# A change to a kernel

A Trainium2 kernel in raw Bass. Each change is traced through the code before it is run; then its result is given, and at the end why.

## The inputs

From the reference program:

~~~python
kernel_name = 'mk_xattn_ffn_d1_seqx_r4_6466b8'
~~~

The reference program's inputs, by name, type and shape:

~~~text
x: float32 [16, 128, 512]
ctx_2048: float32 [16, 128, 512]
L0_xattn_Wq: float32 [512, 512]
L0_xattn_Wk: float32 [128, 512]
L0_xattn_Wv: float32 [128, 512]
L0_xattn_Wfc: float32 [512, 512]
L0_xattn_bfc: float32 [512]
L0_ffn_w_gating: float32 [2, 512, 2048]
L0_ffn_w_linear: float32 [2048, 512]
~~~

## The kernel

This version passes the check below. Parts that the changes do not touch are left out, as marked.

~~~python
from contextlib import ExitStack
import concourse.bass as bass
from concourse import mybir
F32 = mybir.dt.float32
F32R = mybir.dt.float32r
F16 = mybir.dt.float16
BF16 = mybir.dt.bfloat16
FP8 = mybir.dt.float8e4
ALU = mybir.AluOpType
ACT = mybir.ActivationFunctionType
AX_X = mybir.AxisListType.X
AX_XY = mybir.AxisListType.XY
P = 128
D = 512
KT = D // P
BATCHES = 16
SEQ = 128
NB = 2
TOK = NB * SEQ
NP = BATCHES // NB
RING = 4 * NB
HEADS, GROUPS, HD = 32, 8, 16
HPG = HEADS // GROUPS
PAIRS = GROUPS // 2
HIDDEN = 2048
HT = HIDDEN // P
EPS = 1e-5
FP8_MAX = 240.0
QUARTER = HD ** -0.5
TILES = NB * GROUPS
LAG = 3
PBUF = LAG + 1
P32BUF = 3
VPARTS = 3
VW = VPARTS * HD + 1
UHEADS = 2 * HPG
USES = HEADS // UHEADS
SUMS = NB * USES
CHUNK = 1024
MAX_ROWS = 2
SROWS = 96
SBANKS = 2 * HPG
UH = 2
UNITS = HT // UH
W_KV, W_Q, W_FC, W_GATE, W_LIN = 0, 1, 3, 5, 5 + HT
CHUNKS = W_LIN + HT // 2
STAGES = 3
W_PLACE = ["q0", "q1", "q2", "st0", "st1", "st2", "x4", "x6", "l0", "g0", "g1", "l1"]
W_FREE = len(W_PLACE)
W_PLACE += ["st0", "st1", "st2", "l0", "g0", "g1", "st0", "st1", "l1"]
W_PLACE += ["st2", "x6", "st0", "st1", "st2", "st0", "st1", "st2"]
W_DVE = [7, 8, 9, 17, 18, 19, 20, 21, 22]
LIMIT_OF = {c: 1 + (n >= 3) + (n >= 7) for n, c in enumerate(W_DVE)}
W_AHEAD = 2
W_CLAMPED = [c for c in range(W_GATE, CHUNKS) if c not in W_DVE]
CLAMP_SLOTS = ((10,), ())
DVE_SLOTS = ((3, 6, 9), (4, 5, 7, 8, 14, 16))
CLAMPS_UP = (tuple(range(6)), (0, 1, 2, 4, 5, 6))
W_LOADS = (((), range(12, 18), (), range(18, 21)), ((), range(21, 26), range(26, CHUNKS), ()))
W_PARTS = (1, 1, 1, 1, 1)
WARM = 28
SLOTS = TILES + LAG + 1
S_MAX = 3
S_K = {True: (0, 1), False: (0, 1)}
S_V = {True: (1, 2), False: (2, 3)}
S_X = {True: (3, 4), False: (5, 6)}
S_Q = {True: tuple(range(5, 13)), False: tuple(range(8, 16))}
M_UNIT = {True: 2, False: 5}
S_EARLY = {True: {n: 1 for n in range(13, 20)}, False: {15: 1, 16: 1, 17: 1, 18: 2}}
M_EARLY = {True: {n: 1 for n in range(14, 20)}, False: {16: 1, 17: 1, 18: 1}}
EARLY_BANK = ("G1", "T0", "T1")
BIAS_SLOT = (5, 8)
S_NORM = 0
CTX_UNIT = (0, 1, UNITS - 3)
CHAIN_E = dict(turn=0, project=(4, 5, 6, 7), residual=8, rstd=8, norm=9, turn2=13)
CHAIN_0 = dict(turn=-2, project=(-2,) * KT, residual=2, rstd=2, norm=8, turn2=11)
CHAIN_LAST = dict(turn=13, project=(15, 16, 17, 18), residual=20, rstd=19, norm=-2, turn2=-1)
def down_slots(p):
    return [(0, NB * (p - 2)), (GROUPS + 1, NB * (p - 2) + 1)] if p >= 2 else []
def chain_in_e(b):
    return b % NB == 1 and b < BATCHES - 1
def score_range(p, k):
    return range(SBANKS - 1 + k, SBANKS + k + (k == UNITS - 1)) if p == 0 else range(2 * k, 2 * k + 2)
def up_chain(p):
    return NB * p + (p == NP - 1)
def chains(p):
    got = ([(CHAIN_0, 0)] if p == 1 else []) + ([(CHAIN_E, NB * p - 1)] if p else [])
    return got + ([(CHAIN_LAST, BATCHES - 2)] if p == NP - 1 else [])
def early_bank(q, i, s):
    return EARLY_BANK[s] if q >= 2 and i == 0 and s < len(EARLY_BANK) else None
def bank_sequence():
    seq = [(("X", 0, 0), "G0"), (("X", 0, 1), "G1"), (("K", 0), "A0"), (("V", 0), "A1"),
           (("Q", 0, 0), "T0"), (("Q", 0, 1), "T1")]
    seq += [(("S", 0, 0, s), name) for s, name in enumerate(("O0", "O1", "A0", "A1", "G0", "G1", "O0", "O1"))]
    seq += [(("M", 0, 0), "T0")]
    seq += [(("S", 0, 1, s), name) for s, name in enumerate(("A0", "A1", "G0", "G1", "A0", "A1", "G0", "G1"))]
    keys = []
    for p in range(NP):
# ... lines 99 to 102 left out
        if q < NP:
            keys += [("X", q, 0), ("X", q, 1), ("Q", q, 0), ("Q", q, 1)]
            keys += [("S", q, i, s) for i in range(NB) for s in range(SBANKS) if not early_bank(q, i, s)]
    seq += [(key, f"A{n % 2}") for n, key in enumerate(keys)]
    at, last, in_front = {}, {}, {}
    for key, name in seq:
# ... lines 109 to 112 left out
BANK_AT, BANK_USER = bank_sequence()
def xattn_ffn_kernel(nc, x_d, ctx_d, w_d, bfc_d, out_d):
    ctx = ExitStack()
    with ctx:
        def sb(name, shape, dt):
            return ctx.enter_context(nc.sbuf_tensor(name, shape, dt))
        def sem(name):
            return ctx.enter_context(nc.semaphore(name))
# ... lines 121 to 125 left out
        with nc.sbuf_tensor("raw_l", [P, 2, CHUNK], F32) as raw_l:
# ... lines 127 to 142 left out
        with nc.sbuf_tensor("act8_last", [P, HT, NB, SEQ], FP8) as act8_last:
            pass
        kmask = sb("kmask", [P, PAIRS, 2, TOK], F32R)
        with nc.sbuf_tensor("raw", [P, PAIRS, CHUNK], F32) as raw:
# ... lines 147 to 163 left out
        with nc.sbuf_tensor("raw_g", [P, 2, CHUNK], F32) as raw_g:
# ... lines 165 to 173 left out
        bn2 = sb("bn2", [P, NB, 6], F32)
        mv2 = sb("mv2", [P, NB, 2], F32)
        var2 = sb("var2", [P, NB], F32)
        rstd2 = sb("rstd2", [P, NB], F32)
        bank = [ctx.enter_context(nc.psum_tensor(f"bank{i}", [P, D], F32)) for i in range(8)]
        A, T, O, G = bank[0:2], bank[2:4], bank[4:6], bank[6:8]
        bank_named = {f"{name}{n}": pair[n] for name, pair in (("A", A), ("T", T), ("O", O), ("G", G)) for n in range(2)}
        up_bank = [(G[0], G[1]), (O[0], O[1])]
        x_in = [sem(f"x_in{r}") for r in range(RING)]
        c_in = sem("c_in")
        w_in = {name: sem(f"w_in_{name}") for name in dict.fromkeys(W_PLACE)}
        b_in = sem("b_in")
        k_masked, k_stacked, k_masked_first = sem("k_masked"), sem("k_stacked"), sem("k_masked_first")
        q_stacked = [sem(f"q_stacked{h}") for h in range(PAIRS)]
        m_stacked = [sem(f"m_stacked{i}") for i in range(NB)]
        stored = [sem(f"stored{r}") for r in range(RING)]
        parity_ok, filled, consts, sel_in, zeroed, ident8_ok = (
            sem("parity_ok"), sem("filled"), sem("consts"), sem("sel_in"), sem("zeroed"), sem("ident8_ok"))
        w_hi, w_clamp, w_cast, w_conv = sem("w_hi"), sem("w_clamp"), sem("w_cast"), sem("w_conv")
        w_lo = [sem(f"w_lo{c}") for c in range(W_GATE)]
        wk_lo = sem("wk_lo")
        limit_ok = sem("limit_ok")
        c_hi, c_lo = sem("c_hi"), sem("c_lo")
        stat1, mv1_ok, var1_ok, rstd1_ok, xn_ok = (
            sem("stat1"), sem("mv1_ok"), sem("var1_ok"), sem("rstd1_ok"), sem("xn_ok"))
        xT_done, xT_hi, xT_lo = sem("xT_done"), sem("xT_hi"), sem("xT_lo")
        k_done, k_hi, k_lo = sem("k_done"), sem("k_hi"), sem("k_lo")
        v_done, v_half, v_sum, v_hi, v_rest, v_mid, v_ok = (
            sem("v_done"), sem("v_half"), sem("v_sum"), sem("v_hi"), sem("v_rest"), sem("v_mid"), sem("v_ok"))
        q_done, q_hi, q_lo = sem("q_done"), sem("q_hi"), sem("q_lo")
        xb_ok = sem("xb_ok")
        s_done, max_ok, mT_done, mrow_ok = sem("s_done"), sem("max_ok"), sem("mT_done"), sem("mrow_ok")
        st_done, p32_ok, phi_ok, plo_ok = sem("st_done"), sem("p32_ok"), sem("phi_ok"), sem("plo_ok")
        pv_done, orec_ok, osum_ok, ao_ok = sem("pv_done"), sem("orec_ok"), sem("osum_ok"), sem("ao_ok")
        aoT_done, aoT_hi, aoT_lo, fc_done = sem("aoT_done"), sem("aoT_hi"), sem("aoT_lo"), sem("fc_done")
        x1_ok, stat2, mv2_ok, var2_ok, rstd2_ok, xn2_ok, x2T_done, x2T_ok, root1_ok, root2_ok = (
            sem("x1_ok"), sem("stat2"), sem("mv2_ok"), sem("var2_ok"), sem("rstd2_ok"), sem("xn2_ok"),
            sem("x2T_done"), sem("x2T_ok"), sem("root1_ok"), sem("root2_ok"))
        gate_done, ff_done, ff_ok, gelu_ok, prod_ok, act_ok = (
            sem("gate_done"), sem("ff_done"), sem("ff_ok"), sem("gelu_ok"), sem("prod_ok"), sem("act_ok"))
        lin_done, out_ok = sem("lin_done"), sem("out_ok")
        def tok(i):
            return slice(i * SEQ, (i + 1) * SEQ)
        def act_tile(r):
            return act8_last if r == NP - 1 else act8
        def chunk_place(c):
            name = W_PLACE[c]
            if name[0] == "s":
                return stage[:, int(name[2]), :]
            if name[0] in "qlg":
                return {"q": raw, "l": raw_l, "g": raw_g}[name[0]][:, int(name[1]), :]
            r = int(name[1])
            return xr[:, r:r + 2, :].rearrange("p b n -> p (b n)")
        def chunk_fp8(c):
            if c < W_LIN:
                return wgate8[:, c - W_GATE, :, :, :].rearrange("p k a n -> p (k a n)")
            h = 2 * (c - W_LIN)
            return wlin8[:, h:h + 2, :].rearrange("p h n -> p (h n)")
        def chunk_in(c):
            return w_in[W_PLACE[c]], 16 * W_PLACE[:c + 1].count(W_PLACE[c])
        def chunk_free(c):
            if c < W_GATE:
                return w_lo[c], W_PARTS[c]
            return (w_cast, W_CLAMPED.index(c) + 1) if c in W_CLAMPED else (w_conv, W_DVE.index(c) + 1)
        def last_of(name):
            return max(c for c in range(CHUNKS) if W_PLACE[c] == name)
        def bank_free(key):
            kind, q = key[0], key[1]
# ... lines 242 to 249 left out
            if kind == "S":
                return max_ok, TILES * q + SBANKS * key[2] + key[3] + 1
            return mrow_ok, NB * q + key[2] + 1
        def bank_of(*key):
            if key[0] == "S" and early_bank(*key[1:]):
                return bank_named[early_bank(*key[1:])]
            return bank_named[BANK_AT[key]]
        def m_bank(q, i):
            return T[1] if q and i == 0 else bank_of("M", q, i)
        def early_done(q, name):
            return TILES * q + EARLY_BANK.index(name) + 1
        def project_source(q, part):
            if q == 0:
                return ks[:, 1, :, :, :].rearrange("p (u h) a n -> p u (h a) n", u=2)[:, part, :, :]
            return cx[:, part, :, :]
        def chain_banks(b):
            if b == 0:
                return (G[0], G[0], G[0])
            if b == BATCHES - 2:
                return (A[0], A[1], A[0])
            return (G[1], G[1], G[1]) if chain_in_e(b) else (T[0], T[1], T[0])
        def lin_bank(b):
            if b >= BATCHES - 2 * NB:
                return A[b % 2]
            return G[0]
        def root1(i):
            return G[1][:, i:i + 1]
        def root2(b):
            return chain_banks(b)[1][:, NB:NB + 1]
        block = ctx.enter_context(nc.Block())
        @block.sync
        def _(sp):
            def load_chunk(c):
                before = [e for e in range(c) if W_PLACE[e] == W_PLACE[c]]
                if before:
                    sp.wait_ge(*chunk_free(before[-1]))
                sp.dma_start(chunk_place(c), w_d[c]).then_inc(chunk_in(c)[0], 16)
            def load_x(q):
                for b in (NB * q, NB * q + 1):
                    r = b % RING
                    if b >= RING:
                        sp.wait_ge(stored[r], 16 * (b // RING))
                    elif f"x{r - r % 2}" in W_PLACE:
                        sp.wait_ge(*chunk_free(last_of(f"x{r - r % 2}")))
                    sp.dma_start(xr[:, r, :], x_d[b]).then_inc(x_in[r], 16)
            def load_ctx(q):
                if q:
                    sp.wait_ge(c_lo, 2 * q)
                sp.dma_start(cin[:, :, :], ctx_d[q]).then_inc(c_in, 16)
            def mask_k(q):
                sp.wait_ge(k_hi, 2 * (q + 1))
                sp.wait_ge(s_done, TILES * q)
                for hp in range(PAIRS):
                    rows = slice(32 * hp, 32 * hp + 32)
                    sp.dma_start(kmask[rows, hp, :, :].bitcast(F32), khl[rows, 0, :, :].bitcast(F32)).then_inc(k_masked, 16)
            def stack_k(q, hp):
                if hp == 0:
                    sp.wait_ge(k_lo, 2 * (q + 1))
                    if q >= 2:
                        sp.wait_ge(st_done, TILES * (q - 1))
                for slot, part in enumerate((0, 0, 1)):
                    sp.dma_start(ks[32 * slot:32 * slot + 32, q % 2, hp, :, :].bitcast(F32),
                                 khl[32 * hp:32 * hp + 32, part, :, :].bitcast(F32)).then_inc(k_stacked, 16)
            def stack_q(q, hp):
                if hp == (0 if q else PAIRS // 2):
                    sp.wait_ge(q_lo, 2 * (q + 1))
                    if q:
                        sp.wait_ge(st_done, TILES * q)
                    else:
                        for c in range(W_KV, W_FC):
# ... lines 320 to 325 left out
            def stack_max(q, i):
                sp.wait_ge(mrow_ok, NB * q + i + 1)
                n = PAIRS * HPG
                sp.dma_start(qs[SROWS:SROWS + MAX_ROWS, :, :, tok(i)].rearrange("r a j k -> r (a j) k").bitcast(F32),
                             mrow[0:MAX_ROWS * n, i, :].bitcast(F32)).then_inc(m_stacked[i], 16)
            def store(b):
                sp.wait_ge(out_ok, b + 1)
                sp.dma_start(out_d[b], xr[:, b % RING, :]).then_inc(stored[b % RING], 16)
# ... lines 334 to 387 left out
        def _(pe):
            def three(out, a, b, first, last):
                pe.matmul(out, a[1], b[0], start=first, stop=False)
                pe.matmul(out, a[0], b[1], start=False, stop=False)
                return pe.matmul(out, a[0], b[0], start=False, stop=last)
            def take_bank(*key):
                if BANK_USER[key]:
                    pe.wait_ge(*bank_free(BANK_USER[key]))
            def warm_up():
                pe.wait_ge(consts, 1)
                for _ in range(WARM):
                    pe.transpose(O[1][:, 0:P], ident[:, :], ident[:, :])
            def project_k(q, lo, hi):
                if lo == 0:
                    if q == 0:
                        pe.wait_ge(wk_lo, 1)
                    pe.wait_ge(c_lo, 2 * (q + 1))
                    take_bank("K", q)
                for k in range(lo, hi):
                    mm = three(bank_of("K", q)[:, 0:TOK], [wk[:, p, k, :] for p in range(2)],
                               [cx[:, p, k, :] for p in range(2)], k == 0, k == KT - 1)
                if hi == KT:
                    mm.then_inc(k_done, 1)
            def project_v(q, b):
                if b == 0:
                    if q == 0:
                        pe.wait_ge(*chunk_free(W_KV))
                    take_bank("V", q)
                out = bank_of("V", q)[:, 2 * P * b:2 * P * b + 2 * P]
                for k in range(KT):
                    for part in (1, 0):
                        mm = pe.matmul(out, cx[:, part, k, tok(b)], wv[:, k, :, :].rearrange("p a n -> p (a n)"),
                                       start=k == 0 and part == 1, stop=k == KT - 1 and part == 0)
                if b == NB - 1:
                    mm.then_inc(v_done, 1)
            def turn_x(q, i):
                if q == 0 and i == 0:
                    pe.wait_ge(consts, 1)
                pe.wait_ge(xn_ok, NB * q + i + 1)
                take_bank("X", q, i)
                for k in range(KT):
                    mm = pe.transpose(bank_of("X", q, i)[:, k * P:(k + 1) * P], xn[:, i, k * P:(k + 1) * P], ident[:, :])
                mm.then_inc(xT_done, 1)
# ... lines 431 to 444 left out
            def scores(q, i, s):
# ... lines 446 to 451 left out
                if name == "G1":
                    pe.wait_ge(*((x2T_ok, NB * (q - 1)) if q >= 2 else (max_ok, TILES)))
                elif name:
                    pe.wait_ge(phi_ok, TILES * q - 1 + int(name[1]))
                else:
                    take_bank("S", q, i, s)
                pe.matmul(bank_of("S", q, i, s)[:, :], cq[:, 0, j, tok(i)], kmask[:, 2 * half:2 * half + 2, :, tok(i)],
                          start=True, stop=True).then_inc(s_done, 1)
            def turn_max(q, i):
                pe.wait_ge(max_ok, TILES * q + SBANKS * (i + 1))
                if i or q == 0:
                    take_bank("M", q, i)
                elif q >= 2:
                    pe.wait_ge(x1_ok, NB * (q - 1) + 1)
                pe.transpose(m_bank(q, i)[:, 0:P], mneg[:, i, :].bitcast(F32), ident[:, :]).then_inc(mT_done, 1)
            def scores_t(p, n):
# ... lines 468 to 476 left out
                if n >= 2:
                    pe.wait_ge(phi_ok, TILES * p + n - 1)
                elif p >= 2:
                    if n == 0:
                        pe.wait_ge(x2T_ok, NB * (p - 1) + 1)
                    else:
                        pe.wait_ge(x1_ok, NB * (p - 1) + 1)
# ... lines 484 to 486 left out
            def weigh_values(p, n):
# ... lines 488 to 491 left out
                if n % 2 == 0:
# ... lines 493 to 497 left out
                    elif p:
                        pe.wait_ge(ao_ok, SUMS * p - 1 + m)
                pe.wait_ge(plo_ok, TILES * p + n + 1)
                for j in range(HPG):
                    c = (HPG * (n % 2) + j) * VW
# ... lines 503 to 508 left out
            def turn_out(b):
# ... lines 510 to 512 left out
                elif b and not chain_in_e(b):
                    pe.wait_ge(phi_ok, TILES * (p + 1) - 1)
                    if p + 1 < NP:
                        pe.wait_ge(max_ok, early_done(p + 1, "T0"))
                elif b >= NB:
                    pe.wait_ge(ff_ok, UNITS * p - 1)
# ... lines 519 to 522 left out
            def project_out(b, lo, hi):
                if lo == 0:
# ... lines 525 to 529 left out
                    elif b and not chain_in_e(b):
                        pe.wait_ge(phi_ok, TILES * (b // NB + 1))
                        if b // NB + 1 < NP:
                            pe.wait_ge(max_ok, early_done(b // NB + 1, "T1"))
                    if chain_in_e(b) and b < BATCHES - NB - 1:
                        pe.wait_ge(xn_ok, b + 1 + 2 * NB)
# ... lines 536 to 541 left out
            def turn_x2(b):
                if b == 0:
                    pe.wait_ge(ident8_ok, 1)
                if b == 0 or chain_in_e(b):
                    pe.wait_ge(x1_ok, b + 1)
                pe.wait_ge(xn2_ok, b + 1)
                for k in range(KT):
                    mm = pe.matmul(chain_banks(b)[2][:, k * P:(k + 1) * P], xn2[:, k * P:(k + 1) * P], ident8[:, :],
                                   start=True, stop=True)
                mm.then_inc(x2T_done, 1)
            def up(r, v, part):
                u = UNITS * r + v
                out = up_bank[u % 2][part]
                if part == 0:
# ... lines 556 to 558 left out
                    if v == 0:
                        pe.wait_ge(x2T_ok, NB * (r + 1))
                if v >= 2 or r == NP - 1:
                    pe.wait_ge(ff_ok if part else gelu_ok, u - 1)
                elif v == 1:
                    pe.wait_ge(ao_ok, SUMS * (r + 2) - 1 + part)
                else:
                    if r and not part:
                        pe.wait_ge(out_ok, NB * r)
                    if part and r + 2 < NP:
                        pe.wait_ge(max_ok, early_done(r + 2, "G1"))
                pair = slice(NB * (r % 2), NB * (r % 2) + NB)
                for h in range(UH):
# ... lines 572 to 575 left out
            def down(b, lo, hi):
                if lo == 0:
                    if b >= BATCHES - NB:
                        pe.wait_ge(out_ok, b - 1)
                    elif b >= BATCHES - 2 * NB:
                        pe.wait_ge(*((x1_ok if b % NB else x2T_ok), BATCHES - 1))
                    elif b % NB:
                        pe.wait_ge(out_ok, b)
# ... lines 584 to 682 left out
        def _(act):
            def weight_hi(c, pairs):
                act.wait_ge(*chunk_in(c))
                for dst, src in pairs:
                    ins = act.copy(dst, src)
                ins.then_inc(w_hi, 1)
            def square_hi(c, w, h):
                weight_hi(c, [(w[:, 0, 2 * h:2 * h + 2, :], chunk_place(c).rearrange("p (k n) -> p k n", k=2))])
            def chunk_cast(c):
                act.wait_ge(w_clamp, W_CLAMPED.index(c) + 1)
                if c == W_LIN:
                    for name in ("l0", "l1"):
                        act.wait_ge(*chunk_free(last_of(name)))
                act.activation(chunk_fp8(c), chunk_place(c), ACT.Copy, saturate=False).then_inc(w_cast, 1)
            def context_hi(q, h):
                if h == 0:
                    act.wait_ge(c_in, 16 * (q + 1))
                    if q == 1:
                        act.wait_ge(v_done, 1)
                    elif q:
                        act.wait_ge(q_done, 2 * q)
                act.copy(cx[:, 0, 2 * h:2 * h + 2, :], cin[:, 2 * h:2 * h + 2, :]).then_inc(c_hi, 1)
            def keys_hi(q):
                if q == 0:
                    act.wait_ge(parity_ok, 1)
                act.wait_ge(k_done, q + 1)
                if q:
                    act.wait_ge(k_stacked, 16 * 3 * PAIRS * q)
                if q >= 2:
                    act.wait_ge(k_masked, 16 * PAIRS * (q - 1))
                for a in range(2):
                    act.activation(khl[:, 0, a, :], bank_of("K", q)[:, 0:TOK], ACT.Identity,
                                   scale=parity[:, a:a + 1]).then_inc(k_hi, 1)
            def values_half(q):
                act.wait_ge(v_done, q + 1)
                act.copy(vhalf[:, :, :], bank_of("V", q)[:, :].rearrange("p (b a n) -> p b a n", b=NB, a=2)[:, :, 1, :]).then_inc(v_half, 1)
            def values_hi(q):
                act.wait_ge(v_sum, q + 1)
                act.copy(vt[:, q % 2, :, :, 0:HD], vsum[:, :, :].rearrange("p b (g d) -> p b g d", g=GROUPS)).then_inc(v_hi, 1)
            def values_mid(q):
                act.wait_ge(v_rest, q + 1)
                act.copy(vt[:, q % 2, :, :, HD:2 * HD],
                         vrest[:, :, :].rearrange("p b (g d) -> p b g d", g=GROUPS)).then_inc(v_mid, 1)
            def xT_high(q, i):
                act.wait_ge(xT_done, NB * q + i + 1)
                act.copy(project_source(q, 0)[:, :, tok(i)], bank_of("X", q, i)[:, :].rearrange("p (k n) -> p k n", k=KT)).then_inc(xT_hi, 1)
            def queries_hi(q, h):
                if q and h == 0:
                    for hp in range(PAIRS):
                        act.wait_ge(q_stacked[hp], 16 * 3 * q)
                act.wait_ge(q_done, 2 * q + h + 1)
                act.copy(cq[:, 0, 2 * h:2 * h + 2, :],
                         bank_of("Q", q, h)[:, :].rearrange("p (j n) -> p j n", j=2)).then_inc(q_hi, 1)
            def max_rows(q, i):
                act.wait_ge(mT_done, NB * q + i + 1)
                if q:
                    act.wait_ge(m_stacked[i], 16 * q)
                act.copy(mrow[:, i, :], m_bank(q, i)[0:32, 0:P]).then_inc(mrow_ok, 1)
            def weights(p, n):
                e = TILES * p + n
                act.wait_ge(st_done, e + 1)
                if e >= P32BUF:
                    act.wait_ge(plo_ok, e - P32BUF + 1)
                act.activation(p32[:, e % P32BUF, :], T[n % 2][:, :], ACT.Exp, scale=QUARTER).then_inc(p32_ok, 1)
                if e >= PBUF:
                    act.wait_ge(pv_done, e - PBUF + 1)
                act.activation(phi[:, e % PBUF, :], T[n % 2][:, :], ACT.Exp, scale=QUARTER).then_inc(phi_ok, 1)
            def out_hi(b):
                act.wait_ge(aoT_done, b + 1)
                if b:
                    act.wait_ge(fc_done, b)
                act.copy(aoT[:, 0, :, :], chain_banks(b)[0][:, :].rearrange("p (k n) -> p k n", k=KT)).then_inc(aoT_hi, 1)
            def x2_out(b):
                act.wait_ge(x2T_done, b + 1)
                if b >= 2 * NB:
                    act.wait_ge(ff_done, UNITS * (b // NB - 1))
                act.activation(x2T[:, b % (2 * NB), :, :], chain_banks(b)[2][:, :].rearrange("p (k n) -> p k n", k=KT), ACT.Copy,
                               saturate=False).then_inc(x2T_ok, 1)
            def gate_out(u):
                act.wait_ge(gate_done, u + 1)
                if u >= 2:
                    act.wait_ge(prod_ok, u - 1)
                act.activation(gate[:, u % 2, :], up_bank[u % 2][0][:, :], ACT.Gelu_apprx_tanh).then_inc(gelu_ok, 1)
            def ff_out(u):
                act.wait_ge(ff_done, u + 1)
                act.copy(ff[:, u % 2, :], up_bank[u % 2][1][:, :]).then_inc(ff_ok, 1)
            def gelu_table():
                act.activation(spare[:, :], parity[:, 0:1], ACT.Gelu_apprx_tanh)
            def exp_table():
                act.activation(spare[:, :], parity[:, 0:1], ACT.Exp)
            def select_rows(b):
                if b == 0:
                    act.wait_ge(consts, 1)
                sel = max_sel[SROWS:P, :, 0:1].rearrange("p (o a) n -> p o a n", o=1)
                act.copy(ks[SROWS:P, b, :, :, :], sel.broadcast_to([P - SROWS, PAIRS, 2, TOK])).then_inc(sel_in, 1)
            def identity_fp8():
                act.activation(ident8[:, :], ident[:, :], ACT.Copy, saturate=False).then_inc(ident8_ok, 1)
            def mask_first():
                act.wait_ge(zeroed, 1)
                act.wait_ge(k_hi, 2)
                for hp in range(PAIRS):
                    rows = slice(32 * hp, 32 * hp + 32)
                    ins = act.copy(kmask[rows, hp, :, :], khl[rows, 0, :, :].bitcast(F32))
                ins.then_inc(k_masked_first, 1)
            def stack_max_first(q):
                n = MAX_ROWS * PAIRS * HPG
                act.wait_ge(mrow_ok, NB * q + 1)
                act.dma_start(qs[SROWS:SROWS + MAX_ROWS, :, :, tok(0)].rearrange("r a j k -> r (a j) k").bitcast(F32),
                              mrow[0:n, 0, :].bitcast(F32)).then_inc(m_stacked[0], 16)
            def stack_first(hp):
                if hp == 0:
                    act.wait_ge(q_lo, 2)
                    act.wait_ge(wk_lo, 1)
                    for c in range(W_KV, W_FC):
                        act.wait_ge(*chunk_free(c))
                for slot, part in enumerate((0, 1, 0)):
                    act.dma_start(qs[32 * slot:32 * slot + 32, hp, :, :].bitcast(F32),
                                  cq[32 * hp:32 * hp + 32, part, :, :].bitcast(F32)).then_inc(q_stacked[hp], 16)
# ... lines 801 to 831 left out
            for p in range(NP):
                first, last, q = p == 0, p == NP - 1, p + 1
                for n in range(SLOTS):
# ... lines 835 to 843 left out
                    for chain, b in chains(p):
                        if n == chain["turn"]:
                            out_hi(b)
                        if n == chain["turn2"]:
                            x2_out(b)
                    if q < NP:
# ... lines 850 to 860 left out
                        for h in range(2):
                            if n == S_Q[first][4 * h + 3]:
                                queries_hi(q, h)
                    if p and n == TILES - 1:
                        gelu_table()
                c_b = up_chain(p)
                for k in range(UNITS):
# ... lines 868 to 882 left out
                    if p < 2 and k - 1 in CLAMPS_UP[p]:
                        chunk_cast(clamped.pop(0))
                    if q + 1 < NP and 0 <= k - CTX_UNIT[min(p, 2)] < 2:
                        context_hi(q + 1, k - CTX_UNIT[min(p, 2)])
                if p and q < NP:
                    exp_table()
            for u in range(UNITS * (NP - 1), UNITS * NP):
                gate_out(u)
                ff_out(u)
        @block.vector
        def _(dve):
            def low(dst, src, high):
                return dve.tensor_tensor(dst, src, high.bitcast(F32), ALU.subtract)
            def weight_lo(c, triples):
                dve.wait_ge(w_hi, c + 1)
                for dst, src, high in triples:
                    ins = low(dst, src, high)
                ins.then_inc(w_lo[c], 1)
            def square_lo(c, w, h):
                rows = slice(2 * h, 2 * h + 2)
                weight_lo(c, [(w[:, 1, rows, :], chunk_place(c).rearrange("p (k n) -> p k n", k=2), w[:, 0, rows, :])])
            def low_limit():
                dve.memset(G[0][:, 4:5], -FP8_MAX).then_inc(limit_ok, 1)
            def chunk(c):
                dve.wait_ge(*chunk_in(c))
                dve.wait_ge(limit_ok, LIMIT_OF[c])
                dve.scalar_tensor_tensor(chunk_fp8(c), chunk_place(c), FP8_MAX, G[0][:, 4:5].broadcast_to([P, CHUNK]),
                                         ALU.min, ALU.max, saturate=False).then_inc(w_conv, 1)
            def norm_stats(q):
                for i in range(NB):
                    b = NB * q + i
                    dve.wait_ge(x_in[b % RING], 16 * (b // RING + 1))
                    dve.bn_stats(bn1[:, i, :], xr[:, b % RING, :]).then_inc(stat1, 1)
                for i in range(NB):
                    dve.wait_ge(stat1, NB * q + i + 1)
                    dve.bn_aggr(mv1[:, i, :], bn1[:, i, :]).then_inc(mv1_ok, 1)
                dve.wait_ge(mv1_ok, NB * (q + 1))
                dve.tensor_scalar(var1[:, :], mv1[:, :, 1], EPS, None, ALU.add).then_inc(var1_ok, 1)
            def norm_apply(q, i):
                dve.wait_ge(rstd1_ok, q + 1)
                if q:
                    dve.wait_ge(xT_done, NB * (q - 1) + i + 1)
                x0 = xr[:, (NB * q + i) % RING, :]
                if q == 0:
                    dve.tensor_scalar(xn[:, i, :], x0, mv1[:, i, 0:1], rstd1[:, i:i + 1],
                                      ALU.subtract, ALU.mult).then_inc(xn_ok, 1)
                else:
                    if i == 0:
                        dve.wait_ge(*((aoT_lo, NB * (q - 1)) if q >= 2 else (max_ok, TILES)))
                        dve.tensor_copy(G[1][:, 0:NB], rstd1[:, :]).then_inc(root1_ok, 1)
                        dve.wait_ge(root1_ok, q)
                    dve.scalar_tensor_tensor(xn[:, i, :], x0, mv1[:, i, 0:1], root1(i).broadcast_to([P, D]),
                                             ALU.subtract, ALU.mult).then_inc(xn_ok, 1)
            def context_low(q, h):
                rows = slice(2 * h, 2 * h + 2)
                dve.wait_ge(c_hi, 2 * q + h + 1)
                low(cx[:, 1, rows, :], cin[:, rows, :], cx[:, 0, rows, :]).then_inc(c_lo, 1)
            def keys_lo(q):
                dve.wait_ge(k_hi, 2 * (q + 1))
                for a in range(2):
                    dve.scalar_tensor_tensor(khl[:, 1, a, :], bank_of("K", q)[:, 0:TOK], parity[:, a:a + 1],
                                             khl[:, 0, a, :].bitcast(F32), ALU.mult, ALU.subtract).then_inc(k_lo, 1)
            def values_sum(q):
                dve.wait_ge(v_half, q + 1)
                dve.tensor_tensor(vsum[:, :, :], bank_of("V", q)[:, :].rearrange("p (b a n) -> p b a n", b=NB, a=2)[:, :, 0, :],
                                  vhalf[:, :, :], ALU.add).then_inc(v_sum, 1)
            def xT_low(q, i):
                dve.wait_ge(xT_hi, NB * q + i + 1)
                low(project_source(q, 1)[:, :, tok(i)], bank_of("X", q, i)[:, :].rearrange("p (k n) -> p k n", k=KT),
                    project_source(q, 0)[:, :, tok(i)]).then_inc(xT_lo, 1)
            def queries_lo(q, h):
                dve.wait_ge(q_hi, 2 * q + h + 1)
                rows = slice(2 * h, 2 * h + 2)
                low(cq[:, 1, rows, :], bank_of("Q", q, h)[:, :].rearrange("p (j n) -> p j n", j=2),
                    cq[:, 0, rows, :]).then_inc(q_lo, 1)
            def maxima(q, i, s):
                j, half = divmod(s, 2)
                dve.wait_ge(s_done, TILES * q + SBANKS * i + s + 1)
                if q and s == 0:
                    dve.wait_ge(mT_done, NB * (q - 1) + i + 1)
                dst = mneg[:, i, 0:HEADS].rearrange("p (a r j) -> p a r j", a=2, r=PAIRS)
                dve.tensor_reduce(dst[:, :, 2 * half:2 * half + 2, j].rearrange("p a r -> p r a"),
                                  bank_of("S", q, i, s)[:, :].rearrange("p (r a k) -> p r a k", r=2, a=2),
                                  AX_X, ALU.max, negate=True).then_inc(max_ok, 1)
            def orec(b):
                return O[b][:, UHEADS * VW:UHEADS * VW + UHEADS].rearrange("p (h o) -> p h o", o=1)
            def sums(p, m):
                b = m % 2
                o = O[b][:, 0:UHEADS * VW].rearrange("p (h c) -> p h c", h=UHEADS)
                dve.wait_ge(pv_done, TILES * p + 2 * m + 2)
                dve.reciprocal(orec(b), o[:, :, VW - 1:VW]).then_inc(orec_ok, 1)
                dve.wait_ge(orec_ok, SUMS * p + m + 1)
                dve.tensor_reduce(osum[:, b, :].rearrange("p (h d) -> p h d", h=UHEADS),
                                  o[:, :, 0:VPARTS * HD].rearrange("p h (a d) -> p h d a", a=VPARTS),
                                  AX_X, ALU.add).then_inc(osum_ok, 1)
            def divide(p, m):
                i, u = divmod(m, USES)
                b = m % 2
                if u == 0 and p:
                    dve.wait_ge(aoT_done, NB * (p - 1) + i + 1)
                dve.wait_ge(osum_ok, SUMS * p + m + 1)
                dve.tensor_tensor(ao[:, i, u * P:(u + 1) * P].rearrange("p (h d) -> p h d", h=UHEADS),
                                  osum[:, b, :].rearrange("p (h d) -> p h d", h=UHEADS),
                                  orec(b).broadcast_to([P, UHEADS, HD]),
                                  ALU.mult).then_inc(ao_ok, 1)
            def out_lo(b):
                dve.wait_ge(aoT_hi, b + 1)
                low(aoT[:, 1, :, :], chain_banks(b)[0][:, :].rearrange("p (k n) -> p k n", k=KT), aoT[:, 0, :, :]).then_inc(aoT_lo, 1)
            def residual(b):
                i = b % NB
                x1 = xr[:, b % RING, :]
                dve.wait_ge(xb_ok, b + 1)
                dve.wait_ge(fc_done, b + 1)
                dve.tensor_tensor(x1, x1, chain_banks(b)[1][:, :], ALU.add).then_inc(x1_ok, 1)
                dve.wait_ge(x1_ok, b + 1)
                dve.bn_stats(bn2[:, i, :], x1).then_inc(stat2, 1)
                dve.wait_ge(stat2, b + 1)
                dve.bn_aggr(mv2[:, i, :], bn2[:, i, :]).then_inc(mv2_ok, 1)
                dve.wait_ge(mv2_ok, b + 1)
                dve.tensor_scalar(var2[:, i:i + 1], mv2[:, i, 1:2], EPS, None, ALU.add).then_inc(var2_ok, 1)
            def norm2_apply(b):
# ... lines 1004 to 1007 left out
                if b and not chain_in_e(b):
                    dve.tensor_scalar(xn2[:, :], xr[:, b % RING, :], mv2[:, i, 0:1], rstd2[:, i:i + 1],
                                      ALU.subtract, ALU.mult, saturate=False).then_inc(xn2_ok, 1)
                else:
                    dve.tensor_copy(root2(b), rstd2[:, i:i + 1]).then_inc(root2_ok, 1)
                    dve.wait_ge(root2_ok, (b + 1) // NB + 1)
                    dve.scalar_tensor_tensor(xn2[:, :], xr[:, b % RING, :], mv2[:, i, 0:1], root2(b).broadcast_to([P, D]),
                                             ALU.subtract, ALU.mult, saturate=False).then_inc(xn2_ok, 1)
            def product(u):
                dve.wait_ge(gelu_ok, u + 1)
                dve.wait_ge(ff_ok, u + 1)
                dve.tensor_tensor(prod[:, u % 2, :], gate[:, u % 2, :], ff[:, u % 2, :], ALU.mult).then_inc(prod_ok, 1)
            def act_fp8(u):
                r, v = divmod(u, UNITS)
                if r == NP - 1:
                    if v == 0:
                        dve.wait_ge(s_done, TILES * NP)
                elif r and v == 0:
                    dve.wait_ge(lin_done, NB * r)
                dve.wait_ge(prod_ok, u + 1)
                dve.tensor_scalar(act_tile(r)[:, UH * v:UH * (v + 1), :, :].rearrange("p h b n -> p (h b n)"), prod[:, u % 2, :],
                                  FP8_MAX, -FP8_MAX, ALU.min, ALU.max, saturate=False).then_inc(act_ok, 1)
            def finish(b):
                x1 = xr[:, b % RING, :]
                dve.wait_ge(lin_done, b + 1)
                dve.tensor_tensor(x1, x1, lin_bank(b)[:, :], ALU.add).then_inc(out_ok, 1)
# ... lines 1034 to 1057 left out
            for s in range(SBANKS):
                maxima(0, 1, s)
            late = list(W_DVE)
            for p in range(NP):
                first, last, q = p == 0, p == NP - 1, p + 1
                downs = down_slots(p)
                early = 0
                for n in range(SLOTS + 1):
# ... lines 1066 to 1075 left out
                    for chain, b in chains(p):
                        if n == chain["turn"] + 1:
                            out_lo(b)
                        if n == chain["residual"]:
                            residual(b)
                        if n == chain["norm"] + 1:
                            norm2_apply(b)
                    if q < NP:
                        if n == S_NORM:
                            norm_stats(q)
                        if n == S_K[first][1] + 1:
                            keys_lo(q)
                        if n == S_V[first][1]:
                            values_sum(q)
                        for i in range(NB):
                            if n == S_NORM + 2:
                                norm_apply(q, i)
                            if n == S_X[first][i] + 1:
                                xT_low(q, i)
                        for h in range(2):
                            if n == S_Q[first][4 * h + 3] + 1:
                                queries_lo(q, h)
                    if odd and 0 <= m < SUMS:
                        divide(p, m)
                    if p == 0 and n == 0:
                        dve.wait_ge(max_ok, TILES)
                        low_limit()
                    if p == 1 and n in (CHAIN_0["residual"] + 1, CHAIN_0["turn2"] + 2):
                        if n > CHAIN_0["turn2"]:
                            dve.wait_ge(x2T_ok, 1)
                        low_limit()
                    if p < 2 and n in DVE_SLOTS[p]:
                        chunk(late.pop(0))
                u0, c_b = UNITS * (p - 1), up_chain(p)
                per = TILES // UNITS if q < NP else 0
                for k in range(UNITS):
                    if last and k == 1:
                        norm2_apply(BATCHES - 2)
                    if k == last:
                        out_lo(c_b)
                    if q < NP and k == 0:
                        for s in range(early, sum(S_EARLY[first].values())):
                            maxima(q, 0, s)
                        early = sum(S_EARLY[first].values())
                    if not first and k == 2 + last:
                        norm2_apply(c_b)
                    for s in score_range(p, k) if per else ():
                        if p and s % per == per // 2 and k:
                            product(u0 + k - 1)
                            act_fp8(u0 + k - 1)
                        if s >= early:
                            maxima(q, *divmod(s, SBANKS))
# ... lines 1128 to 1130 left out
                    if not first and k == 1 + last:
                        residual(c_b)
                if p:
                    product(u0 + UNITS - 1)
# ... lines 1135 to 1143 left out
        def _(pool):
            def norm_rstd(q):
                pool.wait_ge(var1_ok, q + 1)
                pool.tensor_tensor(rstd1[:, :], var1[:, :], half_neg[:, :], ALU.pow).then_inc(rstd1_ok, 1)
            def norm2_rstd(b):
                i = b % NB
                pool.wait_ge(var2_ok, b + 1)
                pool.tensor_tensor(rstd2[:, i:i + 1], var2[:, i:i + 1], half_neg[:, 0:1], ALU.pow).then_inc(rstd2_ok, 1)
            def context_lo(q, h):
                rows = slice(2 * h, 2 * h + 2)
                pool.wait_ge(c_hi, 2 * q + h + 1)
                pool.tensor_tensor(cx[:, 1, rows, :], cin[:, rows, :], cx[:, 0, rows, :].bitcast(F32), ALU.subtract).then_inc(c_lo, 1)
            def values_rest(q):
                pool.wait_ge(v_hi, q + 1)
                pool.tensor_tensor(vrest[:, :, :].rearrange("p b (g d) -> p b g d", g=GROUPS),
                                   vsum[:, :, :].rearrange("p b (g d) -> p b g d", g=GROUPS),
                                   vt[:, q % 2, :, :, 0:HD], ALU.subtract).then_inc(v_rest, 1)
            def values_low(q):
                pool.wait_ge(v_mid, q + 1)
                pool.tensor_tensor(vt[:, q % 2, :, :, 2 * HD:3 * HD], vrest[:, :, :].rearrange("p b (g d) -> p b g d", g=GROUPS),
                                   vt[:, q % 2, :, :, HD:2 * HD], ALU.subtract).then_inc(v_ok, 1)
            def weights_lo(p, n):
                e = TILES * p + n
                pool.wait_ge(phi_ok, e + 1)
                pool.tensor_tensor(plo[:, e % PBUF, :], p32[:, e % P32BUF, :], phi[:, e % PBUF, :],
                                   ALU.subtract).then_inc(plo_ok, 1)
            def add_bias(q, i):
                x1 = xr[:, (NB * q + i) % RING, :]
                if q == 0 and i == 0:
                    pool.wait_ge(b_in, 16)
                pool.wait_ge(xn_ok, NB * q + i + 1)
                pool.tensor_tensor(x1, x1, bias[:, :], ALU.add).then_inc(xb_ok, 1)
            def weight_low(c, dst, src, high):
                pool.wait_ge(w_hi, c + 1)
                pool.tensor_tensor(dst, src, high.bitcast(F32), ALU.subtract).then_inc(w_lo[c], 1)
            def square_low(c, w, h):
                rows = slice(2 * h, 2 * h + 2)
                weight_low(c, w[:, 1, rows, :], chunk_place(c).rearrange("p (k n) -> p k n", k=2), w[:, 0, rows, :])
            def chunk_clamp(c):
                pool.wait_ge(*chunk_in(c))
                pool.tensor_scalar(chunk_place(c), chunk_place(c), FP8_MAX, -FP8_MAX, ALU.min, ALU.max).then_inc(w_clamp, 1)
            pool.memset(ident[:, :], 0.0).then_inc(filled, 1)
            pool.memset(max_sel[:, :, :], 0.0).then_inc(filled, 1)
# ... lines 1187 to 1198 left out
            half = KT * P
            weight_low(W_KV, wv[:, :, 1, :], chunk_place(W_KV)[:, half:2 * half].rearrange("p (k n) -> p k n", k=KT), wv[:, :, 0, :])
            norm_rstd(0)
            pool.wait_ge(*chunk_free(W_Q + 1))
            for i in range(NB):
                add_bias(0, i)
            values_rest(0)
            values_low(0)
            for h in range(2):
                square_low(W_FC + h, wfc, h)
            for c in W_CLAMPED[0:W_AHEAD]:
                chunk_clamp(c)
            for h in range(2):
                context_lo(1, h)
            clamped = list(W_CLAMPED[W_AHEAD:])
            for p in range(NP):
                first, last, q = p == 0, p == NP - 1, p + 1
                for n in range(SLOTS):
                    if n < TILES:
                        weights_lo(p, n)
                    if q < NP:
                        if n == S_NORM:
                            norm_rstd(q)
                        if n == S_V[first][1] + 2:
                            values_rest(q)
                        if n == S_V[first][1] + 4:
                            values_low(q)
                    if p < 2 and n in CLAMP_SLOTS[p]:
                        chunk_clamp(clamped.pop(0))
                    for i in range(NB):
                        if p and n == BIAS_SLOT[i]:
                            add_bias(p, i)
                    for chain, b in chains(p):
                        if n == chain["rstd"]:
                            norm2_rstd(b)
                for k in range(UNITS):
                    if not first and k == 1 + last:
                        norm2_rstd(up_chain(p))
                    if p < 2 and k in CLAMPS_UP[p]:
                        chunk_clamp(clamped.pop(0))
                    if q + 1 < NP and 0 <= k - CTX_UNIT[min(p, 2)] < 2:
                        context_lo(q + 1, k - CTX_UNIT[min(p, 2)])
def kernel(**inputs):
    import numpy as np
    import concourse.bacc as bacc
    from concourse.bass_utils import run_bass_kernel_spmd
    def host(name):
        return np.asarray(inputs[name])
    x = host("x")
    ctx = host("ctx_2048").reshape(NP, TOK, KT, P).transpose(0, 3, 2, 1)
    wk = host("L0_xattn_Wk").T.reshape(KT, P, P).transpose(1, 0, 2)
    wv = host("L0_xattn_Wv").T.reshape(KT, P, P).transpose(1, 0, 2)
    wq = host("L0_xattn_Wq").reshape(GROUPS, HPG, HD, KT, P).transpose(4, 3, 1, 0, 2)
    wfc = host("L0_xattn_Wfc").T.reshape(KT, P, D).transpose(1, 0, 2)
    gate = host("L0_ffn_w_gating").reshape(2, KT, P, HT, P).transpose(3, 2, 1, 0, 4)
    lin = host("L0_ffn_w_linear").reshape(HT // 2, 2, P, D).transpose(0, 2, 1, 3)
    w = np.concatenate([
        np.concatenate([wk.reshape(1, P, -1), wv.reshape(1, P, -1)], axis=2),
        wq.reshape(P, 2, CHUNK).transpose(1, 0, 2),
        wfc.reshape(P, 2, CHUNK).transpose(1, 0, 2),
        gate.reshape(HT, P, CHUNK),
        lin.reshape(HT // 2, P, CHUNK),
    ])
    arrays = {"x": x, "ctx": ctx, "w": w, "bfc": host("L0_xattn_bfc")}
    arrays = {f"in_{k}": np.ascontiguousarray(v) for k, v in arrays.items()}
    nc = bacc.Bacc("TRN2", target_bir_lowering=False, num_devices=1)
    args = [nc.dram_tensor(k, v.shape, mybir.dt.from_np(v.dtype), kind="ExternalInput").ap() for k, v in arrays.items()]
    out = nc.dram_tensor("out", (BATCHES, SEQ, D), F32, kind="ExternalOutput").ap()
    xattn_ffn_kernel(nc, *args, out)
    r = run_bass_kernel_spmd(nc, [arrays], core_ids=[0])
    return r.results[0]["out"]
~~~

## The check

Each version is built for the chip and then run in the instruction-level simulator with its race detector on. The run must end, and the outputs must be finite and agree with the reference within bounds. A version can fail by a data race, a semaphore race, a deadlock, NaN or inf, wrong values, a read of memory that it has not written, or a refusal by the build. The simulator fills memory that was never written with NaN and refuses most reads of bytes that still belong to an earlier tile.

## Change 1, to the kernel above

~~~diff
--- before.py
+++ after.py
@@ -50,11 +50,10 @@
 W_PLACE += ["st0", "st1", "st2", "l0", "g0", "g1", "st0", "st1", "l1"]
 W_PLACE += ["st2", "x6", "st0", "st1", "st2", "st0", "st1", "st2"]
 W_DVE = [7, 8, 9, 17, 18, 19, 20, 21, 22]
-LIMIT_OF = {c: 1 + (n >= 3) + (n >= 7) for n, c in enumerate(W_DVE)}
 W_AHEAD = 2
 W_CLAMPED = [c for c in range(W_GATE, CHUNKS) if c not in W_DVE]
 CLAMP_SLOTS = ((10,), ())
-DVE_SLOTS = ((3, 6, 9), (4, 5, 7, 8, 14, 16))
+DVE_SLOTS = ((3, 6, 9), (2, 4, 6, 8, 11, 13))
 CLAMPS_UP = (tuple(range(6)), (0, 1, 2, 4, 5, 6))
 W_LOADS = (((), range(12, 18), (), range(18, 21)), ((), range(21, 26), range(26, CHUNKS), ()))
 W_PARTS = (1, 1, 1, 1, 1)
@@ -69,11 +68,11 @@
 S_EARLY = {True: {n: 1 for n in range(13, 20)}, False: {15: 1, 16: 1, 17: 1, 18: 2}}
 M_EARLY = {True: {n: 1 for n in range(14, 20)}, False: {16: 1, 17: 1, 18: 1}}
 EARLY_BANK = ("G1", "T0", "T1")
-BIAS_SLOT = (5, 8)
+BIAS_UNIT = (0, 0)
 S_NORM = 0
 CTX_UNIT = (0, 1, UNITS - 3)
 CHAIN_E = dict(turn=0, project=(4, 5, 6, 7), residual=8, rstd=8, norm=9, turn2=13)
-CHAIN_0 = dict(turn=-2, project=(-2,) * KT, residual=2, rstd=2, norm=8, turn2=11)
+CHAIN_0 = dict(turn=-2, project=(-2,) * KT, residual=1, rstd=1, norm=2, turn2=7)
 CHAIN_LAST = dict(turn=13, project=(15, 16, 17, 18), residual=20, rstd=19, norm=-2, turn2=-1)
 def down_slots(p):
     return [(0, NB * (p - 2)), (GROUPS + 1, NB * (p - 2) + 1)] if p >= 2 else []
@@ -192,7 +191,6 @@
         w_hi, w_clamp, w_cast, w_conv = sem("w_hi"), sem("w_clamp"), sem("w_cast"), sem("w_conv")
         w_lo = [sem(f"w_lo{c}") for c in range(W_GATE)]
         wk_lo = sem("wk_lo")
-        limit_ok = sem("limit_ok")
         c_hi, c_lo = sem("c_hi"), sem("c_lo")
         stat1, mv1_ok, var1_ok, rstd1_ok, xn_ok = (
             sem("stat1"), sem("mv1_ok"), sem("var1_ok"), sem("rstd1_ok"), sem("xn_ok"))
@@ -901,13 +899,10 @@
             def square_lo(c, w, h):
                 rows = slice(2 * h, 2 * h + 2)
                 weight_lo(c, [(w[:, 1, rows, :], chunk_place(c).rearrange("p (k n) -> p k n", k=2), w[:, 0, rows, :])])
-            def low_limit():
-                dve.memset(G[0][:, 4:5], -FP8_MAX).then_inc(limit_ok, 1)
             def chunk(c):
                 dve.wait_ge(*chunk_in(c))
-                dve.wait_ge(limit_ok, LIMIT_OF[c])
-                dve.scalar_tensor_tensor(chunk_fp8(c), chunk_place(c), FP8_MAX, G[0][:, 4:5].broadcast_to([P, CHUNK]),
-                                         ALU.min, ALU.max, saturate=False).then_inc(w_conv, 1)
+                dve.tensor_scalar(chunk_fp8(c), chunk_place(c), FP8_MAX, -FP8_MAX, ALU.min, ALU.max,
+                                  saturate=False).then_inc(w_conv, 1)
             def norm_stats(q):
                 for i in range(NB):
                     b = NB * q + i
@@ -1097,13 +1092,6 @@
                                 queries_lo(q, h)
                     if odd and 0 <= m < SUMS:
                         divide(p, m)
-                    if p == 0 and n == 0:
-                        dve.wait_ge(max_ok, TILES)
-                        low_limit()
-                    if p == 1 and n in (CHAIN_0["residual"] + 1, CHAIN_0["turn2"] + 2):
-                        if n > CHAIN_0["turn2"]:
-                            dve.wait_ge(x2T_ok, 1)
-                        low_limit()
                     if p < 2 and n in DVE_SLOTS[p]:
                         chunk(late.pop(0))
                 u0, c_b = UNITS * (p - 1), up_chain(p)
@@ -1225,9 +1213,6 @@
                             values_low(q)
                     if p < 2 and n in CLAMP_SLOTS[p]:
                         chunk_clamp(clamped.pop(0))
-                    for i in range(NB):
-                        if p and n == BIAS_SLOT[i]:
-                            add_bias(p, i)
                     for chain, b in chains(p):
                         if n == chain["rstd"]:
                             norm2_rstd(b)
@@ -1236,6 +1221,9 @@
                         norm2_rstd(up_chain(p))
                     if p < 2 and k in CLAMPS_UP[p]:
                         chunk_clamp(clamped.pop(0))
+                    for i in range(NB):
+                        if q < NP and k == BIAS_UNIT[i]:
+                            add_bias(q, i)
                     if q + 1 < NP and 0 <= k - CTX_UNIT[min(p, 2)] < 2:
                         context_lo(q + 1, k - CTX_UNIT[min(p, 2)])
 def kernel(**inputs):
~~~

### Trace

1. The diff, hunk by hunk.
- `LIMIT_OF` is deleted. `DVE_SLOTS` for p = 1 goes from (4,5,7,8,14,16) to (2,4,6,8,11,13), which moves `chunk` for W_DVE entries 17, 18, 19, 21 and 22.
- `BIAS_SLOT` becomes `BIAS_UNIT = (0, 0)`. `CHAIN_0` gets residual 1, rstd 1, norm 2, turn2 7; this touches bank G0, xn2, x2T, bn2, var2 and rstd2.
- Semaphore `limit_ok` is deleted.
- `low_limit` and its G0 column 4 go; `chunk` becomes a `tensor_scalar` with two immediates.
- The `low_limit` calls go, together with the waits `max_ok, TILES` and `x2T_ok, 1`.
- On the Pool queue `add_bias(p, i)` leaves the slot loop of p, and `add_bias(q, i)` enters the unit loop at k = 0; this touches xr and `xb_ok`.

2. Chunk lists. W_DVE has 9 entries, and 3 + 6 slots pop 9. The p = 0 slots (3,6,9) are unchanged: 7, 8, 9. For p = 1 the new places are 17@2, 18@4, 19@6, 20@8, 21@11, 22@13. No chunk runs later than before (4,5,7,8,14,16). `w_conv` still ends at 9 in the same order, so `chunk_free` keeps its meaning.

3. Is the new operand form legal? `dve.tensor_scalar(chunk_fp8(c), chunk_place(c), FP8_MAX, -FP8_MAX, ALU.min, ALU.max, saturate=False)` has an SBUF fp32 input and an SBUF fp8 output. `act_fp8` uses the same operations, immediates and flag. Values are min(x,240), then max(.,-240), the same clamp as before. The output is a different tensor from the input, so the split order of the two-port mode does not overlap itself. That mode can hold up Pool on the shared ports, which costs only time.

4. Removed waits. `max_ok, TILES` stood before the memset of G0 and protected G0 from the q = 0 score reads. Does later DVE code need it? `chunk` no longer touches G0, and `norm_apply(1, 0)` carries its own `max_ok, TILES`. `x2T_ok, 1` protected the last memset against the ACT read of G0; with no memset there is nothing left to protect. xn2 reuse between b = 0 and b = 1 lies in `norm2_apply`, whose first lines are left out; b = 1 is still at n = 10, the former memset wait was at n = 13, so it never guarded that write.

5. Loads for the earlier chunks. Chunk 17 (g1) follows 10, which has `w_cast` 3; 18, 19 and 20 follow 12, 13 and 11, with `w_cast` 5, 6 and 4. Pool clamps 11 to 16 at k = 0..5 of p = 0, and ACT casts each one unit later. These precede p = 1. Chunk 21 (st2) follows 14, `w_cast` 7; chunk 22 (x6) follows 7, `w_conv` 1. In the list range(21, 26), 23 needs `w_conv` 5 (chunk 18), 24 needs 6 (chunk 19), and 25 needs 8 (chunk 21). No DVE chunk waits for one of these later loads.

6. Could SP reach load 21 only after a DVE action between slots 11 and 14? The SP loop is left out. The visible `stack_q` first waits for `q_lo` 2*(q+1), whose second half is DVE slot 16, so in the passing order load 21 could not follow it with chunk 21 at 14. `stack_k` needs `keys_lo` at slot 2. `load_x(3)` needs `w_conv` 9 and must follow load 22. No printed wait places load 21 behind slot 11. The unseen placement remains a small risk.

7. Chunk 21 writes wlin8. A buffer over raw_l is suggested by the wait in `chunk_cast` for l0 and l1. Its last readers are 15 (ACT) and 20 (DVE, slot 8). DVE takes 20 before 21. For 15, DVE's `sums` of p = 1 wait for `pv_done`, which follows `plo_ok` and, through it, `phi_ok` of p = 1, the latter issued on ACT's strict FIFO after that cast. Sums at earlier odd slots close it before slot 11.

8. CHAIN_0 at p = 1, b = 0. DVE n = 1: `residual(0)` waits `xb_ok` 1 (Pool before the loop) and `fc_done` 1 (projection in the units of p = 0). It raises `var2_ok`. Pool n = 1: `norm2_rstd(0)` waits `var2_ok` 1. DVE n = 3: `norm2_apply(0)`. PE n = 7: `turn_x2(0)` waits `x1_ok` 1 and `xn2_ok` 1. ACT n = 7: `x2_out(0)` waits `x2T_done` 1. Each link is at an equal or earlier slot than its consumer.

9. Does DVE stall before n = 3? At n = 1, `out_lo(1)` comes after `residual(0)` and needs `aoT_hi` 2 from ACT n = 0, which needs `fc_done` 1. At n = 2, `norm_apply(2, 0)` needs `aoT_lo` 2, just produced, and `rstd1_ok` 3 from Pool n = 0. No circle appears. Batch order also holds: b = 0 runs at 1, 3, 7, and b = 1 at 8, 10, 13, so the shared counters keep one order.

10. G0 hazards. The residual read finishes at `x1_ok`; the DVE copy to G0 column 2 follows. PE's overwrite waits for `xn2_ok`, after the root2 read. ACT reads after `x2T_done`. `up(0, 0, 0)` waits `x2T_ok` 2, so it cannot overwrite early. Bank conflicts are closed by these lines.

11. Buffers overlaid on raw_g: allocations after raw_g are partly left out. If xn2 lies there, its first write at n = 3 follows chunk 17 at slot 2 on DVE. x2T's first ACT write follows `xn2_ok` through PE, so it also follows chunk 17. If x2T instead lay on raw_l[1], chunk 20 at slot 8 would now follow turn2 = 7. The size of raw_l is 8 KiB, matching wlin8 (16 x 512 bytes), so that layout is unlikely, but the allocation lines are not printed.

12. Bias. At p = 0, k = 0, Pool runs `add_bias(1, 0)` and `(1, 1)`, waiting `xn_ok` 3 and 4, made by `norm_apply(1, i)` at DVE n = 2. At p = 3 it handles batches 8 and 9, `xn_ok` 9 and 10. At p = 6 it handles 14 and 15; p = 7 is skipped by `q < NP`. All 16 `xb_ok` increments occur in batch order. The write follows the statistics and normalisation reads through `xn_ok`; x4 and x6 contents arrived before `norm_stats`.

13. Does Pool block in a circle at k = 0? Its wait is for slot n = 2 of the same phase, before the units. `residual` waits `xb_ok` and now finds it raised earlier, including `CHAIN_E` at n = 8 of the next phase. `context_lo` follows, and nothing DVE needs for n = 2 depends on it.

14. Weighing. The riskiest new access is the earlier CHAIN_0 use of G0; `pe.wait_ge(xn2_ok, b + 1)` and `x2T_ok, NB * (r + 1)` close it. The bias write is closed by `xn_ok`. What remains is the unseen x2T placement and SP load position. The forecast is that the version passes.

Verdict before the run: it passes the check (chance of passing: 86 in 100).

### Result

The version passed the check. It also gave the right result on a Trainium2 chip.

## Why change 1 passed

A near version deadlocked:

~~~text
DeadlockException: Deadlock detected!
simulate(): machine quiescent with 23 timeline(s) still parked — deadlock:
  core 0 I-1204: parked on SemWait { wait: SyncWait { sync_type: semaphore, id: 191, ant_name: Some("ao_ok"), wait_mode: sem_ge_imm, wait_value: Some(12), wait_reg: None }, receive_overhead_ns: 12 }
  core 0 I-189: parked on SemWait { wait: SyncWait { sync_type: semaphore, id: 148, ant_name: Some("w_conv"), wait_mode: sem_ge_imm, wait_value: Some(8), wait_reg: None }, receive_overhead_ns: 0 }
[cut]
~~~

From that version to this one (the hunks that bear on the fault; 5 others are left out):

~~~diff
--- before.py
+++ after.py
@@ -51,9 +51,8 @@
 W_PLACE += ["st2", "x6", "st0", "st1", "st2", "st0", "st1", "st2"]
 W_DVE = [7, 8, 9, 17, 18, 19, 20, 21, 22]
-LIMIT_OF = {c: 1 + (n >= 3) + (n >= 7) for n, c in enumerate(W_DVE)}
 W_AHEAD = 2
 W_CLAMPED = [c for c in range(W_GATE, CHUNKS) if c not in W_DVE]
 CLAMP_SLOTS = ((10,), ())
-DVE_SLOTS = ((3, 6, 9), (5, 6, 8, 11, 16, 17))
+DVE_SLOTS = ((3, 6, 9), (2, 4, 6, 8, 11, 13))
 CLAMPS_UP = (tuple(range(6)), (0, 1, 2, 4, 5, 6))
 W_LOADS = (((), range(12, 18), (), range(18, 21)), ((), range(21, 26), range(26, CHUNKS), ()))
@@ -70,9 +69,9 @@
 M_EARLY = {True: {n: 1 for n in range(14, 20)}, False: {16: 1, 17: 1, 18: 1}}
 EARLY_BANK = ("G1", "T0", "T1")
-BIAS_SLOT = (5, 8)
+BIAS_UNIT = (0, 0)
 S_NORM = 0
 CTX_UNIT = (0, 1, UNITS - 3)
 CHAIN_E = dict(turn=0, project=(4, 5, 6, 7), residual=8, rstd=8, norm=9, turn2=13)
-CHAIN_0 = dict(turn=-2, project=(-2,) * KT, residual=2, rstd=2, norm=11, turn2=14)
+CHAIN_0 = dict(turn=-2, project=(-2,) * KT, residual=1, rstd=1, norm=2, turn2=7)
 CHAIN_LAST = dict(turn=13, project=(15, 16, 17, 18), residual=20, rstd=19, norm=-2, turn2=-1)
 def down_slots(p):
~~~

The easiest break is the order of batch 0 (CHAIN_0) and batch 1 (CHAIN_E) on DVE in p = 1, since both take the `else` branch of `norm2_apply` and share cumulative counters. Changed CHAIN_0 has `norm=2`, so batch 0 is normalised at n = 3; CHAIN_E's `norm=9` puts batch 1 at n = 10. `dve.wait_ge(root2_ok, (b + 1) // NB + 1)` then asks for 1 and later 2, each met by that call's own increment.

The near version has `norm=11, turn2=14`. Batch 1 still came at n = 10, batch 0 at n = 12. Batch 1 needs `root2_ok` 2, but at most its own single increment exists, and the second is behind it on the same queue. DVE stops there at the latest; the first lines of `norm2_apply` are left out and might stop it sooner.

The part of the message shown names consequences, not this wait; the rest is cut. `w_conv` 8 counts chunk 21, at slot 16 in the near version, beyond n = 10; the parked waiter is likely SP's load of chunk 25, which reuses st2. `ao_ok` 12 likely is a PE wait on a later `divide` that DVE never issues.

The rule comes from the code: increments are cumulative and issued in queue order. The kernel before the change also kept it, with batch 0 at n = 9.

The trace in hindsight. Step 9 decided it: "b = 0 runs at 1, 3, 7, and b = 1 at 8, 10, 13" recounts correctly, and the near version reversed that order at the last two stages (batch 0 at 12 and 14 against 10 and 13), though the step did not name `root2_ok`. Steps 5, 6, 7, 8 and 11 rested partly on left-out lines: ACT's clamp list, SP's load position, slots of the sums, the batch 0 projection and the buffers overlaid on raw_g and raw_l. The result settles that none of these breaks this version, in the simulator or in the chip run; it does not show what the omitted lines say.

To carry over. When a change moves one batch's chain between slots of an in-order queue, check that batches sharing a cumulative semaphore still reach each stage in batch order, because a wait for a count of 2 cannot pass ahead of the first increment queued behind it.
